# A change to a kernel

A Trainium2 kernel in raw Bass. Each change is traced through the code before it is run; then its result is given, and at the end why.

## The inputs

From the reference program:

~~~python
kernel_name = 'mk_adaln_d1_jaxref_r4_24379b'
_drawn_inputs = setup_inputs
def setup_inputs(seed: int=0):
    np.random.seed(seed)
    _w = jnp.asarray
    def _L0_attn_setup():
        import jax, jax.numpy as jnp
        import numpy as np
        H = 1024
        D = H // 4
        key = jax.random.key(seed)
        k1, k2, k3, k4, k5 = jax.random.split(key, 5)
        x = jax.random.normal(k1, (4, 1024, H), dtype=jnp.float32)
        s_in = 1.0 / np.sqrt(H)
        Wqkv = jax.random.normal(k2, (H, 3 * D), dtype=jnp.float32) * s_in
        bqkv = jax.random.normal(k3, (3 * D,), dtype=jnp.float32) * 0.01
        Wo = jax.random.normal(k4, (D, H), dtype=jnp.float32) * (1.0 / np.sqrt(D))
        bo = jax.random.normal(k5, (H,), dtype=jnp.float32) * 0.01
        return {'x': x, 'Wqkv': Wqkv, 'bqkv': bqkv, 'Wo': Wo, 'bo': bo}
    _L0_attn_in = _L0_attn_setup()
    def _L0_ffn_setup():
        import jax, jax.numpy as jnp
        import numpy as np
        LORA_RANK = 16
        LORA_ALPHA = 16
        LORA_SCALE = LORA_ALPHA / LORA_RANK
        key = jax.random.key(seed)
        k1, k2, k3, k4, k5 = jax.random.split(key, 5)
        B, S, D_IN, D_OUT, N_LORA, R = (8, 512, 1024, 1024, 3, LORA_RANK)
        std = 1.0 / np.sqrt(D_IN)
        x = jax.random.normal(k1, (B, S, D_IN), dtype=jnp.float32)
        weight = jax.random.truncated_normal(k2, -3.0, 3.0, (D_OUT, D_IN), dtype=jnp.float32) * std
        bias = jax.random.normal(k3, (D_OUT,), dtype=jnp.float32) * 0.01
        lora_A = jax.random.normal(k4, (N_LORA, R, D_IN), dtype=jnp.float32) * std
        lora_B = jax.random.normal(k5, (N_LORA, D_OUT, R), dtype=jnp.float32) * 0.02
        lora_start_indices = jnp.arange(4, dtype=jnp.int64) * 2
        return {'x': x, 'weight': weight, 'bias': bias, 'lora_A': lora_A, 'lora_B': lora_B, 'lora_start_indices': lora_start_indices}
    _L0_ffn_in = _L0_ffn_setup()
    _L0_c = _w((lambda *s: np.random.randn(*s).astype(np.float32) * 0.05)(4, 1024))
    _L0_wmod = _w((lambda *s: np.random.randn(*s).astype(np.float32) * 0.05)(1024, 6 * 1024) * 1024 ** (-0.5))
    _d = {'L0_attn_x': _L0_attn_in['x'], 'L0_attn_Wqkv': _L0_attn_in['Wqkv'], 'L0_attn_bqkv': _L0_attn_in['bqkv'], 'L0_attn_Wo': _L0_attn_in['Wo'], 'L0_attn_bo': _L0_attn_in['bo'], 'L0_ffn_weight': _L0_ffn_in['weight'], 'L0_ffn_bias': _L0_ffn_in['bias'], 'L0_ffn_lora_A': _L0_ffn_in['lora_A'], 'L0_ffn_lora_B': _L0_ffn_in['lora_B'], 'L0_ffn_lora_start_indices': _L0_ffn_in['lora_start_indices'], 'L0_c': _L0_c, 'L0_wmod': _L0_wmod}
    _x0 = _d['L0_attn_x']
    _d['L0_attn_x'] = jax.random.normal(jax.random.fold_in(jax.random.key(seed), 1), (4, 1024, 1024), dtype=_x0.dtype)
    del _x0
    return _d
def setup_inputs(seed=0):
    import zlib
    import numpy as np
    out = dict(_drawn_inputs(seed))
    spreads = {}
    factors = {'L0_attn_Wqkv': 3.772,
     'L0_attn_bqkv': 8.0,
     'L0_attn_Wo': 3.732,
     'L0_attn_bo': 64.0,
     'L0_ffn_bias': 64.0,
     'L0_ffn_lora_A': 4.094,
     'L0_ffn_lora_B': 4.12}
    for name, (base, spread) in spreads.items():
        noise = np.random.default_rng([zlib.crc32(name.encode()), seed]).standard_normal(out[name].shape)
        drawn = base * np.exp(spread * noise) if base else spread * noise
        out[name] = jnp.asarray(drawn.astype(out[name].dtype))
    for name, factor in factors.items():
        out[name] = (out[name] * factor).astype(out[name].dtype)
    return out
~~~

## The kernel

This version passes the check below. Parts that the changes do not touch are left out, as marked.

~~~python
from contextlib import ExitStack
import numpy as np
import concourse.bass as bass
from concourse import mybir
F32 = mybir.dt.float32
F32R = mybir.dt.float32r
I32 = mybir.dt.int32
ALU = mybir.AluOpType
ACT = mybir.ActivationFunctionType
AX_X = mybir.AxisListType.X
P = 128
B, S, H = 4, 1024, 1024
D = H // 4
CT = H // P
DT = D // P
BANK = 512
CHUNK = 512
QT = S // P
MODS = 6
SA, CA, GA, SB, CB, GB = range(MODS)
NL, RANK = 3, 16
LO_ROW = 64
WM = 7
EPS = 1e-5
SCALE = float(D) ** -0.5
LAST = B - 1
# ... lines 27 to 43 left out
FIRST = [
# ... lines 45 to 63 left out
ATTENTION = [
# ... lines 65 to 87 left out
ENTER_SECOND = [
# ... lines 89 to 108 left out
SECOND = [
# ... lines 110 to 140 left out
END = [
# ... lines 142 to 150 left out
PROJECTIONS = ("Q", "K", "V", "gates", "gate", "row", "wo_lo")
LAST_ATTENTION = [entry for entry in ATTENTION if entry[0] not in PROJECTIONS]
def build_block(nc, x, wqkv, bqkv, wo, bo, w2, bias, lora_a, lora_b, starts, c, wmod,
                k_ident, k_sel, k_pick, k_which, y):
    with ExitStack() as ctx:
        def sb(name, shape, dt=F32, at=ctx):
            return at.enter_context(nc.sbuf_tensor(name, shape, dt))
        def sem(name):
            return ctx.enter_context(nc.semaphore(name))
        x1_dram = nc.dram_tensor("x1_dram", [B * S, H], F32, kind="Internal").ap()
        w2t_dram = nc.dram_tensor("w2t_dram", [2 * CT // 2, P, 2 * BANK], F32, kind="Internal").ap()
        lora_dram = nc.dram_tensor("lora_dram", [2, P, H], F32, kind="Internal").ap()
        pair = {n: ctx.enter_context(nc.psum_tensor(f"pair{n}", [P, 2 * BANK], F32)) for n in "ABCD"}
# ... lines 164 to 216 left out
            row_bc = sb("row_bc", [P, H], at=first)
            q_hi = sb("q_hi", [P, DT, S], F32R, at=first)
            q_lo = sb("q_lo", [P, DT, S], F32R, at=first)
            k_hi = sb("k_hi", [P, DT, S], F32R, at=first)
            k_lo = sb("k_lo", [P, DT, S], F32R, at=first)
            v_hi = sb("v_hi", [P, QT, D], F32R, at=first)
            v_lo = sb("v_lo", [P, QT, D], F32R, at=first)
        w2_hi = sb("w2_hi", [P, CT, H], F32R)
        w2_lo = sb("w2_lo", [P, CT, H], F32R)
        gate_bc = sb("gate_bc", [P, H])
        row2_bc = sb("row2_bc", [P, H])
        a_stack = sb("a_stack", [P, H], F32R)
        b_stack = sb("b_stack", [P, H], F32R)
        a_used = sb("a_used", [P, H], F32R)
        b_used = sb("b_used", [P, H], F32R)
        pick = sb("pick", [P, 2, P])
        pick_b = sb("pick_b", [P, 2, P], F32R)
        w2t = sb("w2t", [P, 2, 2 * BANK])
        w_sum = sb("w_sum", [P, 2, 2 * BANK])
        res = sb("res", [P, 4, 2 * BANK])
        gated = sb("gated", [P, 2 * BANK])
        w2_rows = gated_alias = None
        w2_rows = res
        ld_const = sem("ld_const")
        ld_c = sem("ld_c")
        ld_lora = sem("ld_lora")
        ld_wm = [sem(f"ld_wm{i}") for i in range(WM)]
        ld_w = [sem(f"ld_w{i}") for i in range(4)]
        ld_xs = [sem(f"ld_xs{i}") for i in range(2)]
        ld_xr = [sem(f"ld_xr{i}") for i in range(2)]
        ld_wo = sem("ld_wo")
        st_x1 = [sem(f"st_x1_{i}") for i in range(2)]
        st_lora = sem("st_lora")
        ld_stack = sem("ld_stack")
        ld_rows = [sem(f"ld_rows{i}") for i in range(2)]
        st_w2t = [sem(f"st_w2t{i}") for i in range(2)]
        ld_w2t = [sem(f"ld_w2t{i}") for i in range(2)]
        ld_res = [sem(f"ld_res{i}") for i in range(4)]
        st_y = [sem(f"st_y{i}") for i in range(4)]
        v_step = sem("v_step")
        g_step = sem("g_step")
        zeroed = sem("zeroed")
        c_expd = sem("c_expd")
        c_silu = sem("c_silu")
        c_turned = sem("c_turned")
        c_ready = sem("c_ready")
        lora_turned = sem("lora_turned")
        lora_hi = sem("lora_hi")
        lora_lo = sem("lora_lo")
        mod_used = sem("mod_used")
        mod_copied = sem("mod_copied")
        mod_turned = sem("mod_turned")
        mod_made = sem("mod_made")
        w_hi_made = sem("w_hi_made")
        w_lo_made = sem("w_lo_made")
        wo_turned = sem("wo_turned")
        wo_row_made = sem("wo_row_made")
        bn_made = sem("bn_made")
        mv_made = sem("mv_made")
        var_eps = sem("var_eps")
        rstd_made = sem("rstd_made")
        x_normed = sem("x_normed")
        h_turned = sem("h_turned")
        h_affine = sem("h_affine")
        h_hi_made = sem("h_hi_made")
        h_lo_made = sem("h_lo_made")
        q_done, k_done, v_done = sem("q_done"), sem("k_done"), sem("v_done")
        q_hi_made, k_hi_made, v_hi_made = sem("q_hi_made"), sem("k_hi_made"), sem("v_hi_made")
        q_lo_made, k_lo_made, v_lo_made = sem("q_lo_made"), sem("k_lo_made"), sem("v_lo_made")
        gates_made = sem("gates_made")
        gate_done = sem("gate_done")
        wo_gated = sem("wo_gated")
        wo_hi_made = sem("wo_hi_made")
        wo_lo_made = sem("wo_lo_made")
        row_done = sem("row_done")
        row_made = sem("row_made")
        s_done = sem("s_done")
        max_made = sem("max_made")
        exp_made = sem("exp_made")
        r_total_made = sem("r_total_made")
        pt_done = sem("pt_done")
        pt_hi_made = sem("pt_hi_made")
        pt_lo_made = sem("pt_lo_made")
        pv_done = sem("pv_done")
        o_hi_made = sem("o_hi_made")
        o_lo_made = sem("o_lo_made")
        o_done = sem("o_done")
        residual_made = sem("residual_made")
        x1_made = sem("x1_made")
        picks_made = sem("picks_made")
        pick_done = sem("pick_done")
        picked_made = sem("picked_made")
        gates2_made = sem("gates2_made")
        gate2_done = sem("gate2_done")
        gate2_made = sem("gate2_made")
        row2_done = sem("row2_done")
        row2_made = sem("row2_made")
        w2_turned = sem("w2_turned")
        w2t_made = sem("w2t_made")
        lora_done = sem("lora_done")
        w_sum_made = sem("w_sum_made")
        w2_hi_made = sem("w2_hi_made")
        w2_lo_made = sem("w2_lo_made")
        f_done = sem("f_done")
        residual2_made = sem("residual2_made")
        y_gated = sem("y_gated")
        y_made = sem("y_made")
        def round_no(stage, b, j, r):
            return 4 * (b + 1) + 2 * j + r + stage * 2 * 2 * B
        def turn_no(stage, b, j, r, half):
            return 2 * round_no(stage, b, j, r) + half
        def f_no(b, j, h, p):
            return QT * (b if j else b + 1) + 4 * j + 2 * h + p
        def wait(eng, s, value):
            if not isinstance(value, int) or value > 0:
                eng.wait_ge(s, value)
        def wait_emptied(eng, before, b, stage):
            if before is None:
                return
            what, i, turn = before
            if turn == LAST:
                b, stage = LAST, 0
            else:
                b = b + turn
            s, value = {
                "turn_c": lambda: (c_ready, 1),
                "turn_lora": lambda: (lora_lo, 2),
                "mod": lambda: (mod_copied, i[0] + 1),
                "mod_turn": lambda: (mod_made, i[0] + 1),
                "turn_wo": lambda: (wo_row_made, 1),
                "T": lambda: (h_affine, 4 * turn_no(stage, b, *i) + 4),
                "Q": lambda: (q_lo_made, 2 * (2 * (b + 1) + i[0]) + 2),
                "K": lambda: (k_lo_made, 2 * (2 * (b + 1) + i[0]) + 2),
                "V": lambda: (v_lo_made, 2 * (b + 1) + i[0] + 1),
                "gate": lambda: (wo_gated, DT * (b + 1) + DT),
                "row": lambda: (row_made, b + 2),
                "S": lambda: (exp_made, QT * b + i[0] + 1),
                "PT": lambda: (pt_lo_made, QT * b + i[0] + 1),
                "PV": lambda: (o_lo_made, 2 * b + i[0] + 1),
                "O": lambda: (x1_made, QT * b + i[0] + 1),
                "pick_a": lambda: (picked_made, 2 * (b + 1) + 1),
                "pick_b": lambda: (picked_made, 2 * (b + 1) + 2),
                "gate2": lambda: (gate2_made, b + 2),
                "row2": lambda: (row2_made, b + 2),
                "turn_w": lambda: (w2t_made, i[0] + 1),
                "W": lambda: (w_sum_made, 8 * (b + 1) + i[0] + 1),
                "F": lambda: (y_gated, f_no(b, *i) + 1),
            }[what]()
            wait(eng, s, value)
        block = ctx.enter_context(nc.Block())
        @block.sync
        def _(sp):
            def load_xs(stage, b, j, r):
                wait(sp, h_turned, turn_no(stage, b, j, r, 0))
                src = x if stage == 0 else x1_dram
                if stage == 1:
                    for i in range(2):
                        wait(sp, st_x1[i], 16 * QT // 2 * (b + 2))
                for i in range(2):
                    row = (b + 1) * S + j * CHUNK + (2 * r + i) * P
                    sp.dma_start(xs[:, i, :], src[bass.ds(row, P), :]).then_inc(ld_xs[i], 16)
            def load_wm(n, q):
                slot, k = n % WM, n % CT
                wait(sp, mod_used, n - WM + 1)
                sp.dma_start(wm[:, slot, :], wmod[k * P:(k + 1) * P, q * H:(q + 1) * H]).then_inc(ld_wm[slot], 16)
            def load_residual(b, t):
                wait(sp, st_x1[t % 2], 16 * (QT // 2 * b + t // 2))
                sp.dma_start(xr[:, t % 2, :], x[bass.ds(b * S + t * P, P), :]).then_inc(ld_xr[t % 2], 16)
            def load_wo(b):
                wait(sp, pt_done, QT * (b + 1))
                sp.dma_start(probs[:, :, :], wo.rearrange("(d p) n -> p d n", p=P)).then_inc(ld_wo, 16)
            sp.dma_start(ident[:, :], k_ident).then_inc(ld_const, 16)
            sp.dma_start(sel[:, :], k_sel).then_inc(ld_const, 16)
            for k in range(WM):
                load_wm(k, CA)
            load_xs(0, -1, 0, 0)
            load_wm(WM, CA)
            for k in range(4):
                load_wm(CT + k, SA)
            for n in range(2):
                sp.dma_start(w_raw[:, 2 * n:2 * n + 2, :], wqkv[2 * n * P:(2 * n + 2) * P, :].rearrange(
                    "(c p) n -> p c n", p=P)).then_inc(ld_w[n], 16)
            for k in range(4, CT):
                load_wm(CT + k, SA)
            for n in range(2, 4):
                sp.dma_start(w_raw[:, 2 * n:2 * n + 2, :], wqkv[2 * n * P:(2 * n + 2) * P, :].rearrange(
                    "(c p) n -> p c n", p=P)).then_inc(ld_w[n], 16)
            load_xs(0, -1, 0, 1)
            load_xs(0, -1, 1, 0)
            for k in range(CT):
                load_wm(2 * CT + k, GA)
                if k == 3:
                    load_xs(0, -1, 1, 1)
            for s, q in ((3, SB), (4, CB), (5, GB)):
                for k in range(CT):
                    load_wm(s * CT + k, q)
            sp.wait_ge(mod_used, MODS * CT)
            load_wo(-1)
            def attention_loads(b, last):
                load_xs(*((1, -1) if last else (0, b)), 0, 0)
                load_residual(b, 0)
                load_residual(b, 1)
                load_xs(*((1, -1) if last else (0, b)), 0, 1)
                load_residual(b, 2)
                load_residual(b, 3)
                load_xs(*((1, -1) if last else (0, b)), 1, 0)
                load_residual(b, 4)
                load_residual(b, 5)
                load_xs(*((1, -1) if last else (0, b)), 1, 1)
                load_residual(b, 6)
                if not last:
                    load_wo(b)
                load_residual(b, 7)
            sp.wait_ge(mod_made, MODS)
            with sp.Fori(0, B - 1) as b:
                attention_loads(b, False)
            attention_loads(LAST, True)
            sp.wait_ge(o_done, QT * B)
            for i in range(2):
                sp.wait_ge(st_x1[i], 16 * QT // 2 * B)
            sp.dma_start(pick[:, :, :], k_pick.rearrange("s p n -> p s n")).then_inc(ld_stack, 16)
            sp.dma_start(a_stack[:, :].bitcast(F32), lora_dram[0]).then_inc(ld_stack, 16)
            sp.dma_start(b_stack[:, :].bitcast(F32), lora_dram[1]).then_inc(ld_stack, 16)
            def load_rows(n):
                h, cp = n // 4, n % 4
                wait(sp, w2_turned, n - 1)
                src = w2[h * BANK:(h + 1) * BANK, cp * 2 * P:(cp + 1) * 2 * P]
                sp.dma_start(w2_rows[:, n % 2, :].rearrange("p (o c) -> p o c", o=4),
                             src.rearrange("(o p) c -> p o c", p=P)).then_inc(ld_rows[n % 2], 16)
            def store_w2t(n):
                sp.wait_ge(w2t_made, n + 1)
                sp.dma_start(w2t_dram[n], w2t[:, n % 2, :]).then_inc(st_w2t[n % 2], 16)
            load_rows(0)
            load_rows(1)
            for n in range(8):
                if n + 2 < 8:
                    load_rows(n + 2)
                store_w2t(n)
            def load_w2t(b, n):
                wait(sp, w_sum_made, 8 * (b + 1) + n - 1)
                sp.wait_ge(st_w2t[n % 2], 16 * 4)
                sp.dma_start(w2t[:, n % 2, :], w2t_dram[n]).then_inc(ld_w2t[n % 2], 16)
            def load_res(b, j, h, p):
                n = f_no(b, j, h, p)
                slot = 2 * h + p
                batch = b if j else b + 1
                if j == 0 and isinstance(b, int) and b < 0:
                    if slot < 2:
                        sp.wait_ge(w2_turned, 8)
                else:
                    sp.wait_ge(st_y[slot], 16 * (2 * batch + j))
                row = batch * S + j * CHUNK + p * 2 * P
                src = x1_dram[bass.ds(row, 2 * P), h * BANK:(h + 1) * BANK].rearrange("(t p) n -> p t n", p=P)
                sp.dma_start(res[:, slot, :].rearrange("p (t n) -> p t n", t=2), src).then_inc(ld_res[slot], 16)
            for slot in (2, 3, 0, 1):
                load_res(-1, 0, slot // 2, slot % 2)
            with sp.Fori(0, B - 1) as b:
                load_xs(1, b, 0, 0)
                load_res(b, 1, 0, 0)
                load_res(b, 1, 0, 1)
                load_w2t(b, 0)
                load_w2t(b, 1)
                load_xs(1, b, 0, 1)
                load_res(b, 1, 1, 0)
                load_res(b, 1, 1, 1)
                load_w2t(b, 2)
                load_w2t(b, 3)
                load_res(b, 0, 0, 0)
                load_w2t(b, 4)
                load_xs(1, b, 1, 0)
                load_w2t(b, 5)
                load_res(b, 0, 0, 1)
                load_w2t(b, 6)
                load_w2t(b, 7)
                load_res(b, 0, 1, 0)
                load_res(b, 0, 1, 1)
                load_xs(1, b, 1, 1)
            for h in range(2):
                for p in range(2):
                    load_res(LAST, 1, h, p)
        @block.gpsimd
        def _(pool):
            nc.gpsimd.memset(power[:, :], -0.5).then_inc(g_step, 1)
            nc.gpsimd.memset(eps[:, :], EPS).then_inc(g_step, 1)
            pool.wait_ge(zeroed, 3)
            pool.dma_start(c_rows[0:B, :], c).then_inc(ld_c, 16)
            for at in (0, LO_ROW):
                pool.dma_start(a_raw[at:at + NL * RANK, :], lora_a.rearrange("n r d -> (n r) d")).then_inc(ld_lora, 16)
                for n in range(NL):
                    pool.dma_start(b_raw[:, :, at + n * RANK:at + (n + 1) * RANK],
                                   lora_b[n].rearrange("(t p) r -> p t r", p=P)).then_inc(ld_lora, 16)
            pool.dma_start(start_i[:, :], starts.partition_broadcast(P)).then_inc(ld_lora, 16)
            pool.dma_start(which[:, :], k_which).then_inc(ld_lora, 16)
            pool.dma_start(bqkvT[:, :], bqkv.rearrange("(f p) -> p f", p=P),
                               allow_slow_non_contiguous=True).then_inc(ld_lora, 16)
            pool.dma_start(boT[:, :], bo.rearrange("(f p) -> p f", p=P),
                               allow_slow_non_contiguous=True).then_inc(ld_lora, 16)
            pool.dma_start(biasT[:, :], bias.rearrange("(f p) -> p f", p=P),
                               allow_slow_non_contiguous=True).then_inc(ld_lora, 16)
            pool.wait_ge(lora_lo, 2)
            pool.dma_start(lora_dram[0], a_both[:, :].bitcast(F32)).then_inc(st_lora, 16)
            pool.dma_start(lora_dram[1], b_both[:, :].bitcast(F32)).then_inc(st_lora, 16)
            def step(entry, b, stage, prep):
                what, i = entry[0], entry[1]
                if what == "stats":
                    n = round_no(*prep, *i)
                    pool.wait_ge(mv_made, 2 * n + 2)
                    nc.gpsimd.tensor_tensor(rstd[:, 0, :], mv[:, :, 1], eps[:, :], ALU.add).then_inc(var_eps, 1)
                    pool.wait_ge(var_eps, n + 1)
                    nc.gpsimd.tensor_tensor(rstd[:, 1, :], rstd[:, 0, :], power[:, :], ALU.pow).then_inc(rstd_made, 1)
                elif what == "radd":
                    t = i[0]
                    pool.wait_ge(ld_xr[t % 2], 16 * (QT // 2 * b + t // 2 + 1))
                    pool.wait_ge(row_made, b + 1)
                    xt = xr[:, t % 2, :]
                    nc.gpsimd.tensor_tensor(xt, xt, row_bc[:, :], ALU.add).then_inc(residual_made, 1)
                elif what == "store":
                    t = i[0]
                    pool.wait_ge(x1_made, QT * b + t + 1)
                    pool.dma_start(x1_dram[bass.ds(b * S + t * P, P), :], xr[:, t % 2, :]).then_inc(st_x1[t % 2], 16)
                elif what == "radd2":
                    j, h, p = i
                    n = f_no(b, j, h, p)
                    slot, batch = 2 * h + p, (b if j else b + 1)
                    pool.wait_ge(ld_res[slot], 16 * (2 * batch + j + 1))
                    pool.wait_ge(row2_made, batch + 1)
                    rt = res[:, slot, :].rearrange("p (t n) -> p t n", t=2)
                    row = row2_bc[:, h * BANK:(h + 1) * BANK].unsqueeze(1).to_broadcast([P, 2, BANK])
                    nc.gpsimd.tensor_tensor(rt, rt, row, ALU.add).then_inc(residual2_made, 1)
                elif what == "y_store":
                    j, h, p = i
                    n = f_no(b, j, h, p)
                    slot, batch = 2 * h + p, (b if j else b + 1)
                    pool.wait_ge(y_made, n + 1)
                    dst = y[bass.ds(batch * S + j * CHUNK + p * 2 * P, 2 * P), h * BANK:(h + 1) * BANK]
                    pool.dma_start(dst.rearrange("(t p) n -> p t n", p=P),
                                   res[:, slot, :].rearrange("p (t n) -> p t n", t=2)).then_inc(st_y[slot], 16)
            pool.wait_ge(g_step, 2)
            for entry in FIRST:
                step(entry, -1, 0, (0, -1))
            with pool.Fori(0, B - 1) as b:
                for entry in ATTENTION:
                    step(entry, b, 0, (0, b))
            for entry in LAST_ATTENTION:
                step(entry, LAST, 0, (1, -1))
            for entry in ENTER_SECOND:
                step(entry, -1, 1, (1, -1))
            with pool.Fori(0, B - 1) as b:
                for entry in SECOND:
                    step(entry, b, 1, (1, b))
            for entry in END:
                step(entry, LAST, 1, (1, LAST))
            for slot in range(4):
                pool.wait_ge(st_y[slot], 16 * 2 * B)
            pool.wait_ge(st_lora, 32)
        @block.scalar
        def _(act):
            def emptied_copy(dst, src, made):
                nc.scalar.activation(dst, src, ACT.Copy).then_inc(made, 1)
            def step(entry, b, stage, prep):
                what, i = entry[0], entry[1]
                ps = pair[entry[2]] if len(entry) > 2 else None
                if what == "turn_lora":
                    act.wait_ge(ld_lora, 16 * 13)
                    nc.scalar.activation(a_both[:, :], a_raw[:, :], ACT.Copy).then_inc(lora_hi, 1)
                    act.wait_ge(lora_turned, 1)
                    nc.scalar.activation(b_both[:, :], ps[:, :], ACT.Copy).then_inc(lora_hi, 1)
                elif what == "mod":
                    act.wait_ge(mod_used, CT * (i[0] + 1))
                    wait(act, mod_turned, i[0])
                    emptied_copy(mod_rows[:, :], ps[:, :], mod_copied)
                elif what == "w_split":
                    n = i[0]
                    act.wait_ge(ld_w[n], 16)
                    c2 = slice(2 * n, 2 * n + 2)
                    nc.scalar.activation(w_hi[:, c2, 0:D], w_raw[:, c2, 0:D], ACT.Copy, scale=SCALE).then_inc(w_hi_made, 1)
                    nc.scalar.activation(w_hi[:, c2, D:], w_raw[:, c2, D:], ACT.Copy).then_inc(w_hi_made, 1)
                elif what == "T":
                    j, r, half = i
                    n = turn_no(*prep, *i)
                    act.wait_ge(h_turned, n + 1)
                    if stage == 0 and entry in FIRST and i == (1, 0, 0):
                        act.wait_ge(st_lora, 32)
                    for sub in range(2):
                        wait(act, h_lo_made, 2 * n + sub)
                        for cc in range(2):
                            ct = 4 * half + 2 * sub + cc
                            nc.scalar.activation(affine[:, cc, :], ps[:, (2 * sub + cc) * 2 * P:(2 * sub + cc + 1) * 2 * P],
                                                 ACT.Identity, bias=cur[:, 1, ct:ct + 1],
                                                 scale=cur[:, 0, ct:ct + 1]).then_inc(h_affine, 1)
                        act.wait_ge(h_affine, 4 * n + 2 * sub + 2)
                        ct = 4 * half + 2 * sub
                        nc.scalar.activation(h_hi[j][:, ct:ct + 2, 2 * r * P:2 * (r + 1) * P], affine[:, :, :],
                                             ACT.Copy).then_inc(h_hi_made, 1)
                elif what in ("Q", "K"):
                    n = 2 * (b + 1) + i[0]
                    done, made, dst, col = (q_done, q_hi_made, q_hi, 0) if what == "Q" else (k_done, k_hi_made, k_hi, DT)
                    act.wait_ge(done, n + 1)
                    for m in range(DT):
                        nc.scalar.activation(dst[:, m, i[0] * CHUNK:(i[0] + 1) * CHUNK], ps[:, m * BANK:(m + 1) * BANK],
                                             ACT.Identity, bias=bqkvT[:, col + m:col + m + 1]).then_inc(made, 1)
                elif what == "V":
                    act.wait_ge(v_done, 2 * (b + 1) + i[0] + 1)
                    emptied_copy(v_hi[:, 4 * i[0]:4 * i[0] + 4, :], ps[:, :], v_hi_made)
                elif what == "gate":
                    for d in range(DT):
                        act.wait_ge(wo_gated, DT * (b + 1) + d + 1)
                        nc.scalar.activation(wo_hi[:, d, :], probs[:, d, :], ACT.Copy).then_inc(wo_hi_made, 1)
                elif what == "row":
                    act.wait_ge(row_done, b + 2)
                    wait(act, residual_made, QT * (b + 1))
                    emptied_copy(row_bc[:, :], ps[:, :], row_made)
                elif what == "S":
                    t = i[0]
                    act.wait_ge(max_made, QT * b + t + 1)
# ... lines 632 to 675 left out
            def n_slot(i):
                return i[0] % 2
# ... lines 678 to 692 left out
            def link(ins):
                chain[0] += 1
                ins.then_inc(v_step, 1)
                dve.wait_ge(v_step, chain[0])
# ... lines 697 to 902 left out
            def product3(out, left, right, first, last):
                nc.tensor.matmul(out, left[0], right[0], start=first, stop=False)
                nc.tensor.matmul(out, left[0], right[1], start=False, stop=False)
                return nc.tensor.matmul(out, left[1], right[0], start=False, stop=last)
            def both(hi, lo, *where):
                return hi[(slice(None),) + where], lo[(slice(None),) + where]
            def spread(ps, col, done):
                for ct in range(CT):
                    last = nc.tensor.transpose(ps[:, ct * P:(ct + 1) * P], col[:, ct:ct + 1].to_broadcast([P, P]), ident[:, :])
                last.then_inc(done, 1)
# ... lines 913 to 1083 left out
_INS = [
# ... lines 1085 to 1087 left out
def kernel(**inputs):
# ... lines 1089 to 1092 left out
    def give(name, a):
        arrays[f"in_{name}"] = a
        args.append(nc.dram_tensor(f"in_{name}", a.shape, mybir.dt.from_np(a.dtype), kind="ExternalInput").ap())
# ... lines 1096 to 1104 left out
    out = nc.dram_tensor("out_y", (B * S, H), F32, kind="ExternalOutput").ap()
# ... lines 1106 to 1109 left out
~~~

## The check

Each version is built for the chip and then run in the instruction-level simulator with its race detector on. The run must end, and the outputs must be finite and agree with the reference within bounds. A version can fail by a data race, a semaphore race, a deadlock, NaN or inf, wrong values, a read of memory that it has not written, or a refusal by the build. The simulator fills memory that was never written with NaN and refuses most reads of bytes that still belong to an earlier tile.

## Change 1, to the kernel above

~~~diff
--- before.py
+++ after.py
@@ -414,8 +414,6 @@
             load_wo(-1)
             def attention_loads(b, last):
                 load_xs(*((1, -1) if last else (0, b)), 0, 0)
-                load_residual(b, 0)
-                load_residual(b, 1)
                 load_xs(*((1, -1) if last else (0, b)), 0, 1)
                 load_residual(b, 2)
                 load_residual(b, 3)
~~~

### Trace

1. The diff has one hunk, in `attention_loads` on the sync queue. It removes `load_residual(b, 0)` and `load_residual(b, 1)`. Each call held a wait on `st_x1[t % 2]` for `16 * (QT // 2 * b + t // 2)` and a DMA of x rows into `xr[:, t % 2, :]` that adds 16 to `ld_xr[t % 2]`. The function is used in the loop `sp.Fori(0, B - 1)` and once for `LAST`, so both uses change.

2. Increments of `ld_xr`. The only printed line that adds to it is in `load_residual`. Before the change a batch had t = 0..7, four loads per slot, 64 per batch per semaphore. Now t = 2..7 remain: three per slot, 48 per batch. Over four batches that makes 192 instead of 256.

3. Waits that go with the removed block. For b = 0, t = 0 and 1, the wait value is 16 * 0 = 0. In the loop b is a loop value and the wait is emitted, met at once. For t = 2 the value is 16 * (4b + 1), which on b = 0 is 16: the store of tile 0 must have completed.

4. Who stores tile 0? The gpsimd `store` step for t = 0 waits `x1_made >= QT * b + 0 + 1` = 1 and then adds 16 to `st_x1[0]`. The `x1_made` producer is in the vector part, which is left out (step is partly left out). By its name and by `"O": lambda: (x1_made, QT * b + i[0] + 1)` it counts once per tile.

5. The gpsimd `radd` step for t = 0, b = 0 waits `ld_xr[0] >= 16 * (4 * 0 + 0 + 1)` = 16. What can supply this 16? Only `load_residual(0, 2)`, since slot 0 takes t = 0, 2, 4, 6. That load sits behind `wait(sp, st_x1[0], 16)`.

6. Does anything else raise `st_x1[0]` to 16? The printed increments of `st_x1` are in the `store` branch only. On gpsimd, `store` of tile 0 comes in list order in `ATTENTION`, whose body is left out. If `radd` 0 comes before `store` 0, the queue halts at `radd` 0. If `store` 0 came first, x1_made 1 would be needed, and the residual tile is what x1 is made from: `residual_made` is added by `radd`, and the store reads `xr[:, t % 2, :]`, the very bytes `radd` writes.

7. Could the vector engine make tile 0 of x1 without the residual? Its wait is in unseen lines. The buffer `xr` is only loaded by `load_residual`, so a version without that wait would already race with `radd`'s in-place write, and the passing kernel does not. The printed `act` line `wait(act, residual_made, QT * (b + 1))` in `row` also counts eight per batch, which fits one `radd` per tile.

8. The cycle on b = 0 is therefore: sync at `load_residual(0, 2)` waits for `st_x1[0] >= 16`; the store of tile 0 waits for `x1_made >= 1`; that needs `radd` 0; `radd` 0 waits for `ld_xr[0] >= 16`; that needs `load_residual(0, 2)`. Slot 1 mirrors it: `radd` 1 needs `ld_xr[1] >= 16`, its only source `load_residual(0, 3)` waits for `st_x1[1] >= 16`.

9. Is the sync queue able to get as far as `load_residual(0, 2)`? Before it stand `load_xs(0, b, 0, 0)` and `load_xs(0, b, 0, 1)`, waiting on `h_turned` through `turn_no`. For b = 0 those are 2 * 4 = 8 and 2 * 5 = 10. The preparation for batch 0 gives turn numbers 0..7, so 8 is met from `FIRST`; 10 needs turns 8 and 9 inside `ATTENTION`. Whether sync stops there or at t = 2, no 16 reaches `ld_xr[0]`.

10. Might a race be reported sooner? Up to the stall `xr` has no load, no `radd` and no store. Work before the loop, meaning weights, modulation and `load_wo(-1)`, keeps its order and its semaphores. The dropped waits were for value 0 on b = 0, so nothing is newly unordered on the first trip. NaN from an unwritten `xr` would need a read, and the `radd` read stands behind the unmet wait.

11. Semaphore races: each `ld_xr[i]` has one adder, on the sync queue, and each following load waits for the store of the earlier tile. No second increment reaches the wait of `radd` 0.

12. Weighing: the stall is met in the first trip of the attention loop, on every schedule, because all three waits are printed and the one unseen link is the vector's dependence on `residual_made`. Even without a cycle through the vector engine, the totals fall short: `radd` for b = 3, t = 6 needs `ld_xr[0] >= 256` where 192 is the most that arrives. The forecast is a deadlock.

Verdict before the run: it deadlocks (chance of passing: 2 in 100).

### Result

The version deadlocked.

~~~text
DeadlockException: Deadlock detected!
simulate(): machine quiescent with 7 timeline(s) still parked — deadlock:
  Core 0: PL waits for SP, SP waits for PL.
  The program has branches, so an instruction said to be still to come may never run.
  Core 0: PL is stuck at I-656 (EventSemaphore, just before kernel.py:530): ld_xr0 (Sem116) is 0 and must be >= 16. SP I-221 (DMACopy, kernel.py:384) would add 16, but comes 1 instruction after I-6752, where SP is stuck; 5 more instructions would add to it.
  Core 0: SP is stuck at I-6752 (FusedRegOps, just before kernel.py:384): st_x1_0 (Sem119) is 0 and must be >= 16. PL I-682 (DMACopy, kernel.py:534) would add 16, but comes 10 instructions after I-656, where PL is stuck; 7 more instructions would add to it.
  Core 0: ACT is stuck at I-1337 (EventSemaphore, just before kernel.py:634): max_made (Sem181) is 7 and must be >= 8. DVE I-2190 (TensorReduce, kernel.py:818) adds 1 on each pass of its loop, and DVE is stuck in that loop at I-2322; 15 more instructions would add to it.
  Core 0: DVE is stuck at I-2322 (TensorScalarPtr, kernel.py:773): rstd_made (Sem158) is 5 and must be >= 6. PL I-648 (TensorTensor, kernel.py:524) adds 1 on each pass of its loop, and PL is stuck in that loop at I-656; 11 more instructions would add to it.
  Core 0: PE is stuck at I-4280 (RegisterAlu, just before kernel.py:1005): pt_lo_made (Sem186) is 5 and must be >= 6. DVE I-2224 (TensorTensor, kernel.py:825) adds 1 on each pass of its loop, and DVE is stuck in that loop at I-2322; 15 more instructions would add to it.
~~~

## Why change 1 failed

Another version passed the same check. Against the failing version:

~~~diff
--- before.py
+++ after.py
@@ -425,7 +425,12 @@
                 if not last:
                     load_wo(b)
                 load_residual(b, 7)
+                if not last:
+                    load_residual(b + 1, 0)
+                    load_residual(b + 1, 1)
             sp.wait_ge(mod_made, MODS)
+            load_residual(0, 0)
+            load_residual(0, 1)
             with sp.Fori(0, B - 1) as b:
                 attention_loads(b, False)
             attention_loads(LAST, True)
~~~

The removed `load_residual(b, 0)` and `load_residual(b, 1)` were the only loads of tiles 0 and 1 into `xr`, and the only increments of `ld_xr` due before tile 2.

On the first trip GpSimd handles `radd` for t = 0 and waits for `ld_xr[0]` at 16 * (4 * 0 + 0 + 1) = 16; the message shows 0. The next load into slot 0 is `load_residual(b, 2)`, which waits for `st_x1[0]` at 16 * (4 * 0 + 1) = 16; the message shows 0 there too. The DMA that would raise it, PL I-682, comes 10 instructions after I-656, where PL is stuck. Hence "PL waits for SP, SP waits for PL". The DVE, ACT and PE waits are likely followers.

The repair cures it. `load_residual(0, 0)` and `load_residual(0, 1)` before the loop feed batch 0, and the calls with `b + 1` feed each later batch behind the store waits on their slots. Slot 0 then gets 1 + 3 * 4 + 3 = 16 loads, which is 256 and matches the last wait.

The deciding rule comes from the code and the message: each wait needs an increment queued behind the other. A chip would be harmed, since the Trainium skill's page "Debugging Trainium Hangs" lists unsatisfiable semaphore waits as a cause of hangs (not run).

The trace in hindsight. The forecast was right. Step 8 decided it: `load_residual(0, 2)` waits for the store of tile 0, which stands behind a `radd` that lacks its load. 

Steps 6 to 8 and 12 rested the link from `radd` 0 to its store on left-out vector lines. The message shows a direct link: I-682 comes after I-656 on PL, so queue order alone closes the cycle.

The result also settles step 9's open doubt: SP passed the `h_turned` waits and stopped at `st_x1_0`. It confirms the zeros of steps 5 and 6. The shortfall of step 12, 192 against 256, recounts correctly but was not reached in the run.

To carry over. When a load is removed or moved in a ring of slots, count the increments of its semaphore against each consumer's wait, first trip and last, and check whether the next load into that slot waits on a store that follows the starved consumer.
